# A change to a kernel

A Trainium2 kernel in Tile. Each change is traced through the code before it is run; then its result is given, and at the end why.

## The kernel

This version passes the check below. Parts that the changes do not touch are left out, as marked.

~~~python
from collections import deque
from contextlib import ExitStack
import numpy as np
import concourse.bass as bass
import concourse.tile as tile
from concourse import mybir
from concourse.masks import make_identity
from concourse._compat import with_exitstack
F32 = mybir.dt.float32
BF16 = mybir.dt.bfloat16
I32 = mybir.dt.int32
AF = mybir.ActivationFunctionType
ALU = mybir.AluOpType
AX = mybir.AxisListType
PSUM = bass.MemoryType.PSUM
P = 128
IB = 512
TB = IB // P
WB = 2 * IB
OWN = 704
# ... lines 21 to 25 left out
def adj_resnorm_d4(ctx: ExitStack, tc: tile.TileContext, x_in, xT_in, adj, adjT, w0g, w0gT, a0, w1a, b1a,
                   w1b, b1b, w2, w2T, att_src, att_dst, b2, w3s, w3n, out):
    nc = tc.nc
    N, F = x_in.shape
    NT = N // P
    NB = N // IB
    NW = N // WB
    HID = w1a.shape[2]
    HH = HID // P
    H = att_src.shape[1]
    FO = F // H
    const = ctx.enter_context(tc.tile_pool(name="const", bufs=1))
    state = ctx.enter_context(tc.tile_pool(name="state", bufs=1))
    small = ctx.enter_context(tc.tile_pool(name="small", bufs=3))
    def load_const(src, shape, name):
        t = const.tile(shape, F32, name=name)
        nc.scalar.dma_start(t, src)
        return t
    x = state.tile([P, NT, F], F32, name="x")
# ... lines 45 to 48 left out
    for g in range(NB):
        nc.scalar.dma_start(xT[:, g * IB:(g + 1) * IB], xT_in[:, g * IB:(g + 1) * IB])
    B1A = load_const(b1a, [P, HH], "B1A")
    B1B = load_const(b1b, [P, 1], "B1B")
    W2 = load_const(w2, [P, F], "W2")
    ATS = load_const(att_src.rearrange("o h f -> (h f) o"), [P, 1], "ATS")
    ATD = load_const(att_dst.rearrange("o h f -> (h f) o"), [P, 1], "ATD")
    B2R = load_const(b2.to_broadcast([P, F]), [P, F], "B2R")
    W2S = const.tile([P, F + H], F32, name="W2S")
    nc.scalar.dma_start(W2S[:, 0:F], w2T)
    W3 = const.tile([P, 2, F], F32, name="W3")
    nc.scalar.dma_start(W3[:, 0, :], w3n)
    nc.scalar.dma_start(W3[:, 1, :], w3s)
    ident = const.tile([P, P], F32, name="ident")
    make_identity(nc, ident)
    eps = const.tile([P, 1], F32, name="eps")
    nc.vector.memset(eps, LN_EPS)
    ones = const.tile([P, 1], F32, name="ones")
    nc.vector.memset(ones, 1.0)
    rdeg = const.tile([P, NT], F32, name="rdeg")
# ... lines 69 to 75 stand in the diff
    def later_constants(psum, name):
        with tc.tile_pool(name="setup", bufs=1) as pool:
            att = pool.tile([P, 2, H], F32, name="att")
            nc.vector.memset(att, 0.0)
            for h in range(H):
                hp = slice(h * FO, (h + 1) * FO)
                nc.vector.tensor_copy(att[hp, 0, h:h + 1], ATS[hp, :])
                nc.vector.tensor_copy(att[hp, 1, h:h + 1], ATD[hp, :])
            nc.vector.memset(WD, 0.0)
            pw = psum.tile([P, 2, H], F32, name=name)
            nc.tensor.matmul(pw, W2, att.rearrange("p s h -> p (s h)"), start=True, stop=True)
            nc.vector.tensor_copy(W2S[:, F:F + H], pw[:, 0, :])
            for part in range(3):
                nc.vector.tensor_copy(WD[:, 32 * part:32 * part + H], pw[:, 1, :])
            rows = pool.tile([96, H], F32, name="rows")
            nc.vector.tensor_reduce(rows, ident[0:96, :].rearrange("p (q c) -> p c q", q=4)[:, 0:H, 0:3], AX.X, ALU.add)
            nc.vector.tensor_copy(selD, rows[:, :, None].to_broadcast([96, H, P]))
            nc.vector.tensor_tensor(W3[:, 1, :], W3[:, 1, :], ident, ALU.add)
# ... lines 94 to 98 left out
    def chunk(pool, src, ib, c, name="chunk"):
        t = pool.tile([P, TB, IB], F32, name=name)
        nc.sync.dma_start(t, src[ib, c])
        return t
# ... lines 103 to 111 left out
    def normalize(r, g):
        tb = slice(g * TB, (g + 1) * TB)
        s = small.tile([P, TB], F32, name="rstd")
        nc.scalar.activation(s, mv[:, tb, 1], AF.Sqrt, bias=eps)
        nc.vector.reciprocal(s, s)
        for k in range(TB):
            nc.vector.tensor_scalar(r[:, k, :], r[:, k, :], mv[:, g * TB + k, 0:1], s[:, k:k + 1],
                                    op0=ALU.subtract, op1=ALU.mult)
    def normalize_x(g, pool, name):
        normalize(x[:, g * TB:(g + 1) * TB, :], g)
        p = transpose4(pool, name, lambda k: x[:, g * TB + k, :])
        nc.scalar.copy(xT[:, g * IB:(g + 1) * IB], p.rearrange("p k i -> p (k i)"))
    def layer0_general(ps_acc, ps_tr, ps_mm):
        nc.scalar.dma_start(xT, xT_in)
        nc.scalar.dma_start(x, x_in.rearrange("(t p) f -> p t f", p=P))
        with tc.tile_pool(name="g0", bufs=1) as l0:
            hw = state.tile([P, NT, F], F32, name="hw", tag="v")
            ep = l0.tile([P, N], F32, name="ep")
            em = l0.tile([P, N], F32, name="em")
            with tc.tile_pool(name="g0a", bufs=2) as l0a, tc.tile_pool(name="g0ld", bufs=4) as ld:
                u = l0a.tile([P, NT, 2], F32, name="u", bufs=1)
                for g in range(NB):
                    blk = slice(g * IB, (g + 1) * IB)
                    pT = ps_acc.tile([P, IB], F32, name="pacc")
                    nc.tensor.matmul(pT, W0, xT[:, blk], start=True, stop=True)
                    hwT = l0a.tile([P, IB], F32, name="hwT")
                    nc.scalar.copy(hwT, pT)
# ... lines 139 to 147 left out
                up = l0a.tile([P, NT, 2, 3], BF16, name="up", bufs=1)
                un = l0a.tile([P, NT, 2, 3], BF16, name="un", bufs=1)
# ... lines 150 to 155 left out
                sel = l0a.tile([6, 2, P], F32, name="sel", bufs=1)
                nc.vector.memset(sel, 0.0)
                nc.vector.memset(sel[0:3, 0, :], 1.0)
                nc.vector.tensor_scalar(sel[:, 1, :], sel[:, 0, :], -1.0, 1.0, op0=ALU.mult, op1=ALU.add)
                for ib in range(NB):
                    pe = ps_acc.tile([6, IB], F32, name="pacc")
                    for c in range(NB):
                        a = chunk(ld, adjT, ib, c)
# ... lines 164 to 167 left out
                        for k in range(TB):
# ... lines 169 to 171 left out
                            nc.tensor.matmul(pe, un[:, jt].rearrange("p s t -> p (s t)"), neg[:, k, :],
                                             start=False, stop=jt == NT - 1)
                    parts = l0a.tile([6, IB], F32, name="parts")
                    nc.scalar.copy(parts, pe)
                    for s, e in ((0, ep), (1, em)):
                        pb = ps_mm.tile([P, IB], F32, name="pmm")
                        nc.tensor.matmul(pb, sel[:, s, :], parts, start=True, stop=True)
                        blk = e[:, ib * IB:(ib + 1) * IB]
                        nc.scalar.copy(blk, pb)
                        nc.vector.scalar_tensor_tensor(blk, blk, ALPHA, blk, op0=ALU.mult, op1=ALU.max)
                lo = l0a.tile([P, 2], F32, name="lo", bufs=1)
# ... lines 183 to 185 left out
                for e in (ep, em):
                    nc.vector.tensor_scalar(e, e, lo[:, 0:1], GAP, op0=ALU.subtract, op1=ALU.add)
            with tc.tile_pool(name="g0r", bufs=2) as l0r:
                for t in range(NT):
                    a = l0r.tile([P, N], F32, name="arow")
                    nc.sync.dma_start(a.rearrange("p (w i) -> p w i", w=NW), adj[:, t // 2, :, t % 2, :].rearrange("w p i -> p w i"))
# ... lines 192 to 194 left out
                    nc.vector.scalar_tensor_tensor(s, a, 0.0, ep, op0=ALU.is_gt, op1=ALU.mult)
                    for h in range(4):
                        q = slice(h * N // 4, (h + 1) * N // 4)
                        sn = l0r.tile([P, N // 4], F32, name="sn")
                        nc.vector.scalar_tensor_tensor(sn, a[:, q], 0.0, em[:, q], op0=ALU.is_lt, op1=ALU.mult)
                        nc.vector.tensor_tensor_reduce(s[:, q], s[:, q], sn, 1.0, 0.0, ALU.add, ALU.max,
                                                       accum_out=mq[:, h:h + 1])
# ... lines 202 to 204 left out
                    nc.scalar.activation(s, s, AF.Exp, bias=m, accum_out=z)
                    nc.vector.reciprocal(z, z)
                    nc.vector.tensor_mul(s, s, a)
                    gT = l0r.tile([P, NT, P], F32, name="gT", bufs=1)
                    po = ps_acc.tile([P, F], F32, name="pacc")
                    for g in range(NB):
                        p = transpose4(ps_tr, "ptr", lambda k: s[:, (g * TB + k) * P:(g * TB + k + 1) * P])
                        nc.scalar.copy(gT[:, g * TB:(g + 1) * TB, :], p)
                    for jt in range(NT):
                        nc.tensor.matmul(po, gT[:, jt, :], hw[:, jt, :], start=jt == 0, stop=jt == NT - 1)
                    nc.vector.scalar_tensor_tensor(x[:, t, :], po, z, x[:, t, :], op0=ALU.mult, op1=ALU.add)
                    stats(x[:, t, :], t)
            for g in range(NB):
                normalize_x(g, ps_tr, "ptr")
    def layer0(ld, ps_acc, ps_tr, ps_mm):
        with tc.tile_pool(name="l0", bufs=1) as l0, tc.tile_pool(name="l0w", bufs=2) as l0w, \
                tc.tile_pool(name="l0k", bufs=3) as l0k, \
                tc.tile_pool(name="ps_den", bufs=2, space=PSUM) as ps_den:
            hw = state.tile([P, NT, F], F32, name="hw", tag="v")
            numT = state.tile([P, N], F32, name="numT", tag="yn")
            edges = xT
            u = l0.tile([P, NT, 2], F32, name="u")
            both = l0.tile([P, NT, 32], BF16, name="both")
            xp = l0.tile([P, NT, 32], BF16, name="xp")
# ... lines 229 to 274 left out
            def product(p, j, a, first, last):
                for k in range(TB):
                    nc.tensor.matmul(p, hw[:, j * TB + k, :], a[:, k, :], start=first and k == 0,
                                     stop=last and k == TB - 1)
# ... lines 279 to 283 left out
            def add(i, p, pe):
                for acc, part in ((numT, p), (edges, pe)):
                    blk = acc[:, i * IB:(i + 1) * IB]
# ... lines 287 to 296 left out
            for i in range(NB):
# ... lines 298 to 303 left out
                for n, j in enumerate(order):
# ... lines 305 to 309 left out
                    own = a
# ... lines 311 to 327 left out
                parts = l0w.tile([P, IB], F32, name="parts")
                nc.scalar.copy(parts, pe)
                sums = columns(parts)
                nc.vector.tensor_copy(e[:, tb], sums[:, :, 0])
                nc.vector.tensor_copy(den[:, tb], sums[:, :, 1])
                nc.vector.scalar_tensor_tensor(e[:, tb], e[:, tb], ALPHA, e[:, tb], op0=ALU.mult, op1=ALU.max)
                nc.vector.tensor_scalar(xe[:, tb], e[:, tb], -E_MAX, E_MAX, op0=ALU.max, op1=ALU.min)
                nc.scalar.activation(xe[:, tb], xe[:, tb], AF.Exp)
                nc.vector.tensor_mul(hw[:, tb, :], hw[:, tb, :], xe[:, tb][:, :, None].to_broadcast([P, TB, F]))
                split3(xp[:, tb, :], 3, xe[:, tb])
                nc.vector.tensor_copy(both[:, tb, 3:6], xp[:, tb, 3:6])
                rest = (i, p, pe, own, pos)
            last = NB * NB
            nc.vector.tensor_reduce(bad[:, last:last + 1], e, AX.X, ALU.max)
            nc.vector.tensor_scalar(bad[:, last:last + 1], bad[:, last:last + 1], E_MAX, None, op0=ALU.is_gt)
            nc.vector.tensor_reduce(bad[:, last + 1:last + 2], e, AX.X, ALU.min)
            nc.vector.tensor_scalar(bad[:, last + 1:last + 2], bad[:, last + 1:last + 2], -E_MAX, None, op0=ALU.is_lt)
            def finish(i):
                tb = slice(i * TB, (i + 1) * TB)
                nc.vector.tensor_add(den[:, tb], columns(edges[:, i * IB:(i + 1) * IB])[:, :, 1], den[:, tb])
                z = small.tile([P, TB], F32, name="z")
                nc.vector.tensor_scalar_max(z, den[:, tb], 1e-27)
                nc.vector.reciprocal(z, z)
                nc.vector.scalar_tensor_tensor(z, den[:, tb], 0.0, z, op0=ALU.is_gt, op1=ALU.mult)
                q = transpose4(ps_tr, "ptr", lambda k: numT[:, (i * TB + k) * P:(i * TB + k + 1) * P])
                for k in range(TB):
                    t = i * TB + k
                    nc.vector.scalar_tensor_tensor(x[:, t, :], q[:, k, :], z[:, k:k + 1], x[:, t, :],
                                                   op0=ALU.mult, op1=ALU.add)
                    stats(x[:, t, :], t)
                normalize_x(i, ps_tr, "ptr")
            finished = []
            todo = []
            late = [lambda: diagonal(*rest), lambda: above(NB - 3, kept[NB - 3]), lambda: above(NB - 2, kept[NB - 2])]
            late_done = [[NB - 1], [NB - 3], [NB - 2]]
            for i in range(NB - 3):
                p = None
                for j in range(i + 3, NB):
                    a = chunk(ld, adjT, i, j)
                    if p is None:
                        p = ps_acc.tile([P, IB], F32, name="pacc")
                        pe = ps_den.tile([P, IB], F32, name="pden")
                    edge_sums(pe, masks(a), j, xp, j == i + 3, j == NB - 1)
                    product(p, j, a, j == i + 3, j == NB - 1)
                    if i == 0 and j == i + 3:
                        late.pop(0)()
                        todo += late_done.pop(0)
                    elif todo:
                        finished.append(todo.pop(0))
                        finish(finished[-1])
                add(i, p, pe)
                todo.append(i)
                if late:
                    late.pop(0)()
                    todo += late_done.pop(0)
            for i in todo:
                finish(i)
                finished.append(i)
            total = small.tile([P, 2], F32, name="total")
            nc.vector.tensor_reduce(total[:, 0:1], bad, AX.X, ALU.add)
# ... lines 388 to 392 left out
    def network(usual):
        with ExitStack() as whole:
            enter = lambda **kw: whole.enter_context(tc.tile_pool(reuse_waits="tile", **kw))
            with ExitStack() as first, ExitStack() as l1h_pool:
                ps_acc, ps_tr, ps_mm = [first.enter_context(tc.tile_pool(name=n, bufs=2, space=PSUM, reuse_waits="tile"))
                                        for n in ("ps_acc", "ps_tr", "ps_mm")]
                if not usual:
                    layer0_general(ps_acc, ps_tr, ps_mm)
                    finished = list(range(NB))
                ld = enter(name="ld", bufs=5)
                if usual:
                    finished = layer0(ld, ps_acc, ps_tr, ps_mm)
                dv = state.tile([96, N], BF16, name="dv")
                l1w = enter(name="l1w", bufs=2)
                l1h = l1h_pool.enter_context(tc.tile_pool(name="l1h", bufs=1, reuse_waits="tile"))
# ... lines 408 to 411 left out
                def elu(dst, p, bias):
                    r = l1w.tile([P, IB], F32, name="elu_r")
                    n = l1w.tile([P, IB], F32, name="elu_n")
                    nc.scalar.activation(r, p, AF.Relu, bias=bias)
                    nc.vector.tensor_scalar(n, p, bias, 0.0, op0=ALU.add, op1=ALU.min)
                    nc.scalar.activation(n, n, AF.Exp)
                    nc.vector.scalar_tensor_tensor(dst, n, -1.0, r, op0=ALU.add, op1=ALU.add)
                def propagate(stationary, order=range(NB), beside=None):
                    for ib in range(NB):
                        p = ps_acc.tile([P, IB], F32, name="pacc")
                        for n, c in enumerate(order):
                            a = chunk(ld, adjT, ib, c)
                            for k in range(TB):
                                nc.tensor.matmul(p, stationary(c * TB + k), a[:, k, :], start=n == 0 and k == 0,
                                                 stop=n == NB - 1 and k == TB - 1)
                            if beside and n == 0:
                                beside(p, ib)
                        yield ib, slice(ib * IB, (ib + 1) * IB), p
                t1 = state.tile([P, NT, F], F32, name="t1", tag="yn")
# ... lines 431 to 436 left out
                for ib, blk, p in propagate(lambda jt: x[:, jt, :], finished):
                    nc.scalar.copy(t1T[:, blk], p)
                    q = transpose4(ps_tr, "ptr", lambda k: t1T[:, (ib * TB + k) * P:(ib * TB + k + 1) * P])
                    nc.vector.tensor_copy(t1[:, ib * TB:(ib + 1) * TB, :], q)
                v = state.tile([P, NT, F], F32, name="v")
                for ib, blk, p in propagate(lambda jt: t1[:, jt, :]):
                    t2T = l1w.tile([P, IB], F32, name="t2T")
                    nc.vector.scalar_tensor_tensor(t2T, p, 2.0, xT[:, blk], op0=ALU.mult, op1=ALU.subtract)
                    for hh in range(HH):
                        ph = ps_mm.tile([P, IB], F32, name="pmm")
                        for k, r in enumerate((xT[:, blk], t1T[:, blk], t2T)):
                            nc.tensor.matmul(ph, W1A[:, k, hh * P:(hh + 1) * P], r, start=k == 0, stop=k == 2)
                        elu(hT[:, hh, blk], ph, B1A[:, hh:hh + 1])
# ... lines 450 to 455 left out
                w = state.tile([P, NT, F], F32, name="w", tag="yn")
# ... lines 457 to 460 left out
                for ib, blk, p in propagate(lambda jt: v[:, jt, :], beside=times_w1):
                    lvT = l1w.tile([P, IB], F32, name="t2T")
                    nc.scalar.copy(lvT, p)
# ... lines 464 to 466 left out
                    for hh in range(HH):
                        nc.tensor.matmul(ph, wd[:, hh, :], hT[:, hh, blk], start=hh == 0, stop=hh == HH - 1)
                    nc.scalar.copy(h0T[:, blk], ph)
            ps_nd = enter(name="ps_nd", bufs=1, space=PSUM)
            ps_a = [enter(name="ps_a", bufs=1, space=PSUM)]
            ps_p = enter(name="ps_p", bufs=1, space=PSUM)
            ps_x = enter(name="ps_x", bufs=1, space=PSUM)
            hc = state.tile([P, NT, H, FO], F32, name="hc", tag="v")
            y = xT.rearrange("p (t f) -> p t f", f=F)
            first_sums = ExitStack()
            ps_first = first_sums.enter_context(tc.tile_pool(name="ps_first", bufs=1, space=PSUM, reuse_waits="tile"))
            l2w = enter(name="l2w", bufs=1)
            def block_end(ib, p):
# ... lines 480 to 487 stand in the diff
                for t in range(ib * TB, (ib + 1) * TB):
                    stats(x[:, t, :], t)
                s = small.tile([P, TB], F32, name="rstd")
                m = small.tile([P, TB], F32, name="mean")
                nc.scalar.activation(s, mv[:, tb, 1], AF.Sqrt, bias=eps)
                nc.vector.reciprocal(s, s)
                nc.vector.scalar_tensor_tensor(m, mv[:, tb, 0], -1.0, s, op0=ALU.mult, op1=ALU.mult)
                for k in range(TB):
                    r = x[:, ib * TB + k, :]
                    nc.scalar.activation(r, r, AF.Identity, bias=m[:, k:k + 1], scale=s[:, k:k + 1])
                yield
                yield
                q = transpose4(ps_x, "px", lambda k: x[:, ib * TB + k, :])
                nc.scalar.copy(xT[:, blk], q.rearrange("p k i -> p (k i)"))
                nc.gpsimd.tensor_tensor(x[:, tb, :], x[:, tb, :], B2R[:, None, :].to_broadcast([P, TB, F]), ALU.add)
                yield
                yield
                for half in range(2):
                    two = slice(ib * TB + 2 * half, ib * TB + 2 * half + 2)
                    pn = ps_x.tile([P, 2, F + H], F32, name="px")
                    for k in range(2):
                        t = ib * TB + 2 * half + k
                        nc.tensor.matmul(pn[:, k, :], xT[:, t * P:(t + 1) * P], W2S, start=True, stop=True)
                    nc.scalar.activation(cs[:, two, :], pn[:, :, F:F + H], AF.Exp, scale=0.2)
                    nc.scalar.activation(es[:, two, :], pn[:, :, F:F + H], AF.Exp, scale=0.8)
                    for k in range(2):
                        t = ib * TB + 2 * half + k
                        nc.vector.tensor_mul(hc[:, t], pn[:, k, 0:F].rearrange("p (h f) -> p h f", f=FO),
                                             cs[:, t, :][:, :, None].to_broadcast([P, H, FO]))
                    yield
            def block_targets(ib):
# ... lines 519 to 574 stand in the diff
                        self.den = self.sums.tile([P, IB], F32, name="den")
# ... lines 576 to 589 stand in the diff
                    yield
                    rd = small.tile([P, TB, 4], F32, name="rd")
                    nc.vector.reciprocal(rd, q.rearrange("p k (g f) -> p k g f", f=FO)[:, :, :, 0])
# ... lines 593 to 613 stand in the diff
                    for t in range(b * TB, (b + 1) * TB):
                        stats(x[:, t, :], t)
                    sj = s[:, j * TB:(j + 1) * TB]
                    nc.scalar.activation(sj, mv[:, b * TB:(b + 1) * TB, 1], AF.Sqrt, bias=eps)
                    yield
                    nc.vector.reciprocal(sj, sj)
                    for half in range(2):
                        q = ps_x.tile([P, 2, 2, F], F32, name="px")
                        for k in range(2):
                            nc.tensor.matmul(q[:, k].rearrange("p s f -> p (s f)"), xb[:, 2 * half + k, :],
                                             W3.rearrange("p s f -> p (s f)"), start=True, stop=True)
                        for k in range(2):
                            t = b * TB + 2 * half + k
                            scale = sj[:, 2 * half + k:2 * half + k + 1]
# ... lines 628 to 645 stand in the diff
                    if last:
                        layer3_out(ib)
                    yield True
            def layer3_out(ib):
                q = transpose4(ps_x, "px", lambda k: acc3[:, (ib * TB + k) * P:(ib * TB + k + 1) * P])
                o = l2w.tile([P, TB, F], F32, name="o", tag="tau", bufs=3)
                for k in range(TB):
                    t = ib * TB + k
                    nc.vector.scalar_tensor_tensor(o[:, k, :], q[:, k, :], rdeg[:, t:t + 1], x[:, t, :],
                                                   op0=ALU.mult, op1=ALU.add)
                    stats(o[:, k, :], t)
                normalize(o, ib)
                nc.scalar.dma_start(out[ib * IB:(ib + 1) * IB, :].rearrange("(k p) f -> p k f", p=P), o)
            acc3 = state.tile([P, N], F32, name="acc3", tag="yn")
            with tc.manual_schedule(engines={mybir.EngineType.PE, mybir.EngineType.DVE, mybir.EngineType.Activation,
                                             mybir.EngineType.Pool}):
# ... lines 662 to 675 stand in the diff
                        if r is not None or queue[0].gi_frame is not None:
# ... lines 677 to 762 stand in the diff
        network(False)
def kernel(x, adj, L0_gnn_W, L0_gnn_a, L1_gnn_W0, L1_gnn_b0, L1_gnn_W1, L1_gnn_b1, L2_gnn_weight,
           L2_gnn_att_src, L2_gnn_att_dst, L2_gnn_bias, L3_gnn_W_self, L3_gnn_W_neigh):
    import concourse.bacc as bacc
    from concourse.bass_utils import run_bass_kernel_spmd
    x, adj = np.asarray(x), np.asarray(adj)
    def blocks(v, rows, cols):
        return v.reshape(v.shape[0] // rows, rows // P, P, v.shape[1] // cols, cols).transpose(3, 0, 2, 1, 4)
    column_blocks = lambda v: np.asarray(v).reshape(-1, P).T
    host = {
        "x": x, "xT": x.T, "adj": blocks(adj, 2 * P, 2 * IB), "adjT": blocks(adj.T, IB, IB),
        "w0g": L0_gnn_W, "w0gT": np.asarray(L0_gnn_W).T, "a0": column_blocks(L0_gnn_a),
        "w1a": L1_gnn_W0, "b1a": column_blocks(L1_gnn_b0), "w1b": L1_gnn_W1, "b1b": column_blocks(L1_gnn_b1),
# ... lines 776 to 780 left out
    for name, value in host.items():
        v = np.ascontiguousarray(value)
        arrays[f"in_{name}"] = v
        args.append(nc.dram_tensor(f"in_{name}", v.shape, mybir.dt.from_np(v.dtype), kind="ExternalInput").ap())
    args.append(nc.dram_tensor("out_0", x.shape, mybir.dt.from_np(x.dtype), kind="ExternalOutput").ap())
# ... lines 786 to 789 left out
~~~

## The check

Each version is built for the chip and then run in the instruction-level simulator with its race detector on. The run must end, and the outputs must be finite and agree with the reference within bounds. A version can fail by a data race, a semaphore race, a deadlock, NaN or inf, wrong values, a read of memory that it has not written, or a refusal by the build. The simulator fills memory that was never written with NaN and refuses most reads of bytes that still belong to an earlier tile. Tile gives a tile its slot at its first write; tiles of one tag take their slots in the order in which the code first writes them, while other ready work may be reordered; a deadlock over slots is found when the kernel is built.

## Change 1, to the kernel above

~~~diff
--- before.py
+++ after.py
@@ -69,7 +69,7 @@
     mv = const.tile([P, NT, 2], F32, name="mv")
     es = const.tile([P, NT, H], F32, name="es")
     cs = const.tile([P, NT, H], F32, name="cs")
-    deg = const.tile([P, NT, NW], F32, name="deg")
+    deg = const.tile([P, NT, NW + 1], F32, name="deg")
     flag = const.tile([1, 1], I32, name="flag")
     WD = const.tile([P, 96], F32, name="WD")
     selD = const.tile([96, H, P], BF16, name="selD")
@@ -480,8 +480,14 @@
                 blk = slice(ib * IB, (ib + 1) * IB)
                 tb = slice(ib * TB, (ib + 1) * TB)
                 oT = l1w.tile([P, IB], F32, name="t2T")
+                r = l1w.tile([P, IB], F32, name="elu_r")
+                n = l1w.tile([P, IB], F32, name="elu_n")
                 nc.vector.tensor_add(oT, p, h0T[:, blk])
-                elu(oT, oT, B1B)
+                nc.vector.tensor_scalar(n, oT, B1B, 0.0, op0=ALU.add, op1=ALU.min)
+                nc.scalar.activation(n, n, AF.Exp)
+                nc.scalar.activation(r, oT, AF.Relu, bias=B1B)
+                yield
+                nc.vector.scalar_tensor_tensor(oT, n, -1.0, r, op0=ALU.add, op1=ALU.add)
                 yield
                 q = transpose4(ps_x, "px", lambda k: oT[:, k * P:(k + 1) * P])
                 nc.vector.tensor_add(x[:, tb, :], q, x[:, tb, :])
@@ -519,56 +525,77 @@
                 blk = slice(ib * IB, (ib + 1) * IB)
                 pd = ps_x.tile([96, IB], F32, name="px")
                 nc.tensor.matmul(pd, WD, xT[:, blk], start=True, stop=True)
-                d = l1w.tile([96, IB], F32, name="elu_r")
-                nc.scalar.activation(d, pd, AF.Exp, scale=-0.8)
-                nc.scalar.copy(dv[:, blk], d)
-                yield
-                yield
-                nc.vector.tensor_sub(d, d, dv[:, blk])
-                nc.scalar.copy(dv[32:64, blk], d[32:64, :])
-                nc.scalar.copy(dv[64:96, blk], d[64:96, :])
-                yield
-                nc.vector.tensor_sub(d[64:96, :], d[64:96, :], dv[64:96, blk])
-                nc.scalar.copy(dv[64:96, blk], d[64:96, :])
+                nc.scalar.activation(pd, pd, AF.Exp, scale=-0.8)
+                nc.scalar.copy(dv[:, blk], pd)
+                yield
+                yield
+                nc.vector.tensor_sub(pd, pd, dv[:, blk])
+                nc.scalar.copy(dv[32:64, blk], pd[32:64, :])
+                nc.scalar.copy(dv[64:96, blk], pd[64:96, :])
+                yield
+                nc.vector.tensor_sub(pd[64:96, :], pd[64:96, :], dv[64:96, blk])
+                nc.scalar.copy(dv[64:96, blk], pd[64:96, :])
                 yield
             def weights(nt, head, den):
                 return cs[:, nt, head:head + 1].to_broadcast([P, FO]) if den else hc[:, nt, head, :]
-            class Heads:
-                def __init__(self, mp, hp):
-                    self.mp, self.hp = mp, hp
+            class Pass:
+                def __init__(self, blocks, heads):
+                    self.blocks, self.heads = blocks, heads
+                    self.parts = [(h, b) for h in heads for b in blocks]
+                    self.wide = len(blocks) == 2
+                    self.mp, self.half = blocks[0] // 2, blocks[0] % 2
                     self.D, self.made = None, 0
-                    self.sums = ps_first if (mp, hp) == (0, 0) else ps_nd
+                    self.sums = ps_nd
                 def load(self, nt):
-                    if nt % 2 == 0:
-                        self.a2 = ld.tile([P, 2, WB], F32, name="chunk")
-                        nc.sync.dma_start(self.a2, adj[self.mp, nt // 2])
-                    a = self.a2[:, nt % 2, :]
-                    ap = ps_a[nt % len(ps_a)].tile([P, WB], F32, name="a")
-                    nc.scalar.activation(ap, a, AF.Copy, accum_out=deg[:, nt, self.mp:self.mp + 1])
+                    if self.wide:
+                        if nt % 2 == 0:
+                            self.a2 = ld.tile([P, 2, WB], F32, name="chunk")
+                            nc.sync.dma_start(self.a2, adj[self.mp, nt // 2])
+                        a = self.a2[:, nt % 2, :]
+                        ap = ps_a[nt % len(ps_a)].tile([P, WB], F32, name="a")
+                    else:
+                        if nt % 4 == 0:
+                            self.a2 = ld.tile([P, 2, WB], F32, name="chunk").rearrange("p r (t i) -> p r t i", t=2)
+                            for r in range(2):
+                                nc.sync.dma_start(self.a2[:, r], adj[self.mp, nt // 2 + r, :, :, self.half * IB:(self.half + 1) * IB])
+                        if nt % 2 == 0:
+                            self.ap2 = ps_a[nt // 2 % 2].tile([P, WB], F32, name="a").rearrange("p (t i) -> p t i", t=2)
+                        a = self.a2[:, nt // 2 % 2, nt % 2, :]
+                        ap = self.ap2[:, nt % 2, :]
+                    s = self.mp + (0 if self.wide else self.half)
+                    nc.scalar.activation(ap, a, AF.Copy, accum_out=deg[:, nt, s:s + 1])
                     return a, ap
-                def targets(self, mbs=range(2)):
+                def targets(self, parts=range(4)):
                     if self.D is None:
-                        self.D = l2w.tile([P, 2, 2, IB], F32, name="D", bufs=2)
-                    for mb in mbs:
-                        for h in range(2):
-                            d = ps_x.tile([P, IB], F32, name="px")
-                            nc.tensor.matmul(d, selD[:, 2 * self.hp + h, :],
-                                             dv[:, self.mp * WB + mb * IB:self.mp * WB + (mb + 1) * IB],
-                                             start=True, stop=True)
-                            nc.scalar.copy(self.D[:, h, mb, :], d)
-                            self.made += 1
-                            yield
+                        self.D = l2w.tile([P, 4, IB], F32, name="D", bufs=2)
+                    for q in parts:
+                        head, block = self.parts[q]
+                        d = ps_x.tile([P, IB], F32, name="px")
+                        nc.tensor.matmul(d, selD[:, head, :], dv[:, block * IB:(block + 1) * IB], start=True, stop=True)
+                        nc.scalar.copy(self.D[:, q, :], d)
+                        self.made += 1
+                        yield
                 def step(self, nt, a, ap):
                     assert self.made == 4
-                    tau = l2w.tile([P, 2, WB], F32, name="tau", bufs=3)
-                    tau2 = l2w.tile([P, 2, WB], F32, name="tau2", bufs=3)
-                    for h in range(2):
-                        nc.vector.scalar_tensor_tensor(tau[:, h, :], self.D[:, h].rearrange("p b i -> p (b i)"),
-                                                       es[:, nt, 2 * self.hp + h:2 * self.hp + h + 1], ap,
-                                                       op0=ALU.max, op1=ALU.mult)
-                    nc.vector.tensor_tensor(tau2[:, 0, 0:OWN], tau[:, 0, 0:OWN], ap[:, 0:OWN], ALU.mult)
-                    nc.gpsimd.tensor_tensor(tau2[:, 0, OWN:WB], tau[:, 0, OWN:WB], a[:, OWN:WB], ALU.mult)
-                    nc.gpsimd.tensor_tensor(tau2[:, 1, :], tau[:, 1, :], a, ALU.mult)
+                    tau = l2w.tile([P, 4, IB], F32, name="tau", bufs=3)
+                    tau2 = l2w.tile([P, 4, IB], F32, name="tau2", bufs=3)
+                    n = 2 if self.wide else 1
+                    flat = lambda t: t.rearrange("p q i -> p (q i)")
+                    for q in range(0, 4, n):
+                        head = self.parts[q][0]
+                        nc.vector.scalar_tensor_tensor(flat(tau[:, q:q + n]), flat(self.D[:, q:q + n]),
+                                                       es[:, nt, head:head + 1], ap, op0=ALU.max, op1=ALU.mult)
+                    if self.wide:
+                        t, t2 = flat(tau), flat(tau2)
+                        nc.vector.tensor_tensor(t2[:, 0:OWN], t[:, 0:OWN], ap[:, 0:OWN], ALU.mult)
+                        nc.gpsimd.tensor_tensor(t2[:, OWN:WB], t[:, OWN:WB], a[:, OWN:WB], ALU.mult)
+                        nc.gpsimd.tensor_tensor(t2[:, WB:2 * WB], t[:, WB:2 * WB], a, ALU.mult)
+                    else:
+                        own = OWN // 2
+                        rep = lambda v, q: v[:, None, :].to_broadcast([P, q, v.shape[1]])
+                        nc.vector.tensor_tensor(tau2[:, 0:2, 0:own], tau[:, 0:2, 0:own], rep(ap[:, 0:own], 2), ALU.mult)
+                        nc.gpsimd.tensor_tensor(tau2[:, 0:2, own:IB], tau[:, 0:2, own:IB], rep(a[:, own:IB], 2), ALU.mult)
+                        nc.gpsimd.tensor_tensor(tau2[:, 2:4, :], tau[:, 2:4, :], rep(a, 2), ALU.mult)
                     return tau, tau2
                 def product(self, is_den, nt, r):
                     if nt == 0 and is_den:
@@ -576,14 +603,12 @@
                     elif nt == 0:
                         self.num = self.sums.tile([P, IB], F32, name="num")
                     acc = self.den if is_den else self.num
-                    for h in range(2):
-                        for mb in range(2):
-                            q = 32 * (2 * h + mb)
-                            nc.tensor.matmul(acc[q:q + 32, :], weights(nt, 2 * self.hp + h, is_den),
-                                             r[:, h, mb * IB:(mb + 1) * IB], start=nt == 0, stop=nt == NT - 1)
+                    for q, (head, _) in enumerate(self.parts):
+                        nc.tensor.matmul(acc[32 * q:32 * q + 32, :], weights(nt, head, is_den), r[:, q, :],
+                                         start=nt == 0, stop=nt == NT - 1)
                     if nt == NT - 1:
                         if is_den:
-                            self.nd = l2w.tile([P, 2, IB], F32, name="nd")
+                            self.nd = l2w.tile([P, 2, IB], F32, name="nd", bufs=2)
                         nc.scalar.copy(self.nd[:, int(is_den), :], acc)
                 def finish(self):
                     q = transpose4(ps_x, "px", lambda k: self.nd[:, 1, k * P:(k + 1) * P])
@@ -593,21 +618,19 @@
                     yield
                     q = transpose4(ps_x, "px", lambda k: self.nd[:, 0, k * P:(k + 1) * P])
                     yield
-                    z = l2w.tile([P, TB, 2, 2, FO], F32, name="z")
-                    nc.vector.tensor_mul(z.rearrange("p k h b f -> p (k h b) f"),
-                                         q.rearrange("p k (g f) -> p (k g) f", f=FO),
+                    z = l2w.tile([P, TB, 4, FO], F32, name="z")
+                    nc.vector.tensor_mul(z.rearrange("p k q f -> p (k q) f"), q.rearrange("p k (g f) -> p (k g) f", f=FO),
                                          rd.rearrange("p k g -> p (k g)")[:, :, None].to_broadcast([P, TB * 4, FO]))
-                    for mb in range(2):
-                        xb = x[:, (2 * self.mp + mb) * TB:(2 * self.mp + mb + 1) * TB,
-                               2 * self.hp * FO:(2 * self.hp + 2) * FO].rearrange("p k (h f) -> p k h f", f=FO)
-                        eng = nc.vector if (self.mp, self.hp) == (NW - 1, H // 2 - 1) else nc.gpsimd
-                        eng.tensor_tensor(xb, z[:, :, :, mb, :], xb, ALU.add)
+                    n, f = len(self.blocks), slice(self.heads[0] * FO, (self.heads[-1] + 1) * FO)
+                    for i, b in enumerate(self.blocks):
+                        xb = x[:, b * TB:(b + 1) * TB, f].rearrange("p k (h f) -> p k h f", f=FO)
+                        eng = nc.vector if self is passes[-1] else nc.gpsimd
+                        eng.tensor_tensor(xb, z.rearrange("p k (h b) f -> p k h b f", b=n)[:, :, :, i, :], xb, ALU.add)
                     yield
-            def layer3_blocks(mp):
+            def layer3_blocks(blocks):
                 yield
                 s = small.tile([P, 2 * TB], F32, name="rstd2")
-                for j in range(2):
-                    b = 2 * mp + j
+                for j, b in enumerate(blocks):
                     q = transpose4(ps_x, "px", lambda k: x[:, b * TB + k, :])
                     xb = l2w.tile([P, TB, P], F32, name="xb", tag="z")
                     nc.scalar.copy(xb, q)
@@ -628,18 +651,18 @@
                             nc.scalar.activation(y[:, t, :], q[:, k, 0, :], AF.Copy, scale=scale)
                             nc.scalar.activation(x[:, t, :], q[:, k, 1, :], AF.Copy, scale=scale)
                         yield
-            def layer3_product(mp):
+            def layer3_product(blocks):
+                first, last = blocks[0] == 0, blocks[-1] == NB - 1
                 for ib in range(NB):
                     blk = slice(ib * IB, (ib + 1) * IB)
-                    last = mp == NW - 1
                     p = (ps_nd.tile([P, IB], F32, name="num") if last and ib % 2 else ps_p.tile([P, IB], F32, name="pp"))
-                    for c in range(2):
-                        a = chunk(ld, adjT, ib, 2 * mp + c)
+                    for c in blocks:
+                        a = chunk(ld, adjT, ib, c)
                         for k in range(TB):
-                            nc.tensor.matmul(p, y[:, (2 * mp + c) * TB + k, :], a[:, k, :],
-                                             start=c == 0 and k == 0, stop=c == 1 and k == TB - 1)
-                            yield c == 1 and k == TB - 1
-                    if mp == 0:
+                            end = c == blocks[-1] and k == TB - 1
+                            nc.tensor.matmul(p, y[:, c * TB + k, :], a[:, k, :], start=c == blocks[0] and k == 0, stop=end)
+                            yield end
+                    if first:
                         nc.scalar.copy(acc3[:, blk], p)
                     else:
                         nc.vector.tensor_add(acc3[:, blk], p, acc3[:, blk])
@@ -662,14 +685,13 @@
                 chains = deque()
                 pieces = deque()
                 behind = deque()
-                passes = [Heads(mp, hp) for mp in range(NW) for hp in range(H // 2)]
+                passes = [Pass([2 * mp, 2 * mp + 1], [2 * hp, 2 * hp + 1]) for mp in range(NW - 1) for hp in range(H // 2)]
+                passes += [Pass([b], list(range(H))) for b in range(NB - 2, NB)]
+                passes[0].sums = ps_first
                 held = NT - 2 * TB
-                todo = deque((heads, nt) for nt in range(held) for heads in passes[0:2])
-                todo += [(heads, nt) for heads in passes[0:2] for nt in range(held, NT)]
-                todo += [(heads, nt) for heads in passes[2:] for nt in range(NT)]
-                steps = len(todo)
+                todo = deque((p, nt) for nt in range(NT) for p in passes[0:2])
+                todo += [(p, nt) for p in passes[2:] for nt in range(NT)]
                 ahead = passes[0].load(0)
-                credit = 0.0
                 def one(queue):
                     while queue:
                         r = next(queue[0], None)
@@ -677,86 +699,101 @@
                             return r
                         queue.popleft()
                     return True
-                def start_product(mp):
-                    pieces.append(layer3_product(mp))
+                def start_product(blocks):
+                    pieces.append(layer3_product(blocks))
                     return
                     yield
-                def products():
-                    if len(behind) > 1:
-                        heads, nt, tau, _ = behind[-2]
-                        heads.product(True, nt, tau)
-                    if len(behind) > 2:
-                        heads, nt, _, tau2 = behind.popleft()
-                        heads.product(False, nt, tau2)
-                        if nt == NT - 1:
-                            if heads is passes[0]:
-                                first_sums.close()
-                                ps_a.append(enter(name="ps_a2", bufs=1, space=PSUM))
-                            chains.append(heads.finish())
-                            if heads.hp == H // 2 - 1:
-                                chains.append(layer3_blocks(heads.mp))
-                                chains.append(start_product(heads.mp))
                 def step():
                     nonlocal ahead
-                    heads, nt = todo.popleft()
-                    tau, tau2 = heads.step(nt, *ahead)
+                    this, nt = todo.popleft()
+                    tau, tau2 = this.step(nt, *ahead)
                     if nt == NT - 1:
-                        later = passes.index(heads) + 2
+                        later = passes.index(this) + 2
                         if later < len(passes):
                             chains.append(passes[later].targets())
-                    if todo and not (todo[0][1] == nt and heads is passes[0]):
+                    if todo and not (todo[0][1] == nt and this is passes[0]):
                         ahead = todo[0][0].load(todo[0][1])
-                    behind.append((heads, nt, tau, tau2))
-                    products()
-                ready = 0
+                    behind.append((this, nt, tau, tau2))
+                def num(this, nt, tau2):
+                    this.product(False, nt, tau2)
+                    if nt == NT - 1 and this is not passes[-1]:
+                        if this is passes[0]:
+                            first_sums.close()
+                            ps_a.append(enter(name="ps_a2", bufs=1, space=PSUM))
+                        chains.append(this.finish())
+                        if this.heads[-1] == H - 1:
+                            chains.append(layer3_blocks(this.blocks))
+                            chains.append(start_product(this.blocks))
+                def products():
+                    if len(behind) > 2:
+                        this, nt, _, tau2 = behind.popleft()
+                        num(this, nt, tau2)
+                    for this, nt, tau, _ in behind:
+                        this.product(True, nt, tau)
+                    this, nt, _, tau2 = behind.popleft()
+                    num(this, nt, tau2)
                 for ib in range(NB):
                     early = ib == 1
                     p = ps_nd.tile([P, IB], F32, name="num") if early else ps_p.tile([P, IB], F32, name="pp")
+                    ready = 0
                     for c in range(NB):
                         a = chunk(ld, adjT, ib, c)
                         for k in range(TB):
                             nc.tensor.matmul(p, w[:, c * TB + k, :], a[:, k, :], start=c == 0 and k == 0,
                                              stop=c == NB - 1 and k == TB - 1)
-                            if (c, k) == (NB - 1, TB - 1):
-                                chains.append(block_end(ib, p))
-                                if ib < NB - 1:
-                                    chains.append(block_targets(ib))
-                                if ib < 2:
-                                    chains += [heads.targets([ib]) for heads in passes[0:2]]
-                            if k % 2:
+                            if k % 2 and (c, k) != (NB - 1, TB - 1):
                                 one(chains)
-                        if c == 3:
-                            ready = ib * TB
-                        for _ in range(int(ib > 2 or (ib, c) == (2, NB - 1)) + int(ib > 2 and c == NB - 1)):
-                            if todo[0][1] < min(ready, held):
-                                step()
+                        ready = (ib if c >= 3 else ib - 1) * TB
+                        end = c == NB - 1
+                        if end:
+                            chains.append(block_end(ib, p))
+                            if ib < NB - 1:
+                                chains.append(block_targets(ib))
+                            if ib < 2:
+                                chains += [this.targets(range(ib, 4, 2)) for this in passes[0:2]]
+                        steps = ib >= 2 and end or ib > 2 and c % 2 or ib > 4 and c == 4
+                        if steps and todo[0][1] < min(ready, held):
+                            step()
+                            if end:
+                                one(chains)
+                            step()
+                            products()
+                        elif end:
+                            one(chains)
                 while chains:
+                    one(chains)
+                    step()
                     one(chains)
                     one(chains)
                     step()
+                    products()
                 chains.append(block_targets(NB - 1))
+                credit = 0.0
                 while todo:
+                    one(chains)
                     step()
-                    credit = min(credit + 1.3, 2.0) if pieces else 0.0
-                    while credit >= 1.0:
+                    if todo[0][0] is passes[1] and todo[0][1] == NT - 1:
+                        for _ in range(4):
+                            one(chains)
+                    one(chains)
+                    step()
+                    products()
+                    credit = min(credit + 2.67, 4.0) if pieces else 0.0
+                    while credit >= 1.0 and pieces:
                         credit -= 1.0
                         if one(pieces):
                             credit = 0.0
-                    one(chains)
-                heads, nt, _, tau2 = behind.popleft()
-                heads.product(False, nt, tau2)
-                heads, nt, tau, tau2 = behind.popleft()
-                heads.product(True, nt, tau)
-                heads.product(False, nt, tau2)
+                this, nt, _, tau2 = behind.popleft()
+                num(this, nt, tau2)
                 nc.vector.tensor_reduce(rdeg, deg, AX.X, ALU.add)
                 nc.vector.tensor_scalar_max(rdeg, rdeg, 1.0)
                 nc.vector.reciprocal(rdeg, rdeg)
-                for chain in (heads.finish(), layer3_blocks(NW - 1)):
+                for chain in (this.finish(), layer3_blocks(this.blocks)):
                     for _ in chain:
                         one(pieces)
                 while pieces:
                     one(pieces)
-            for _ in layer3_product(NW - 1):
+            for _ in layer3_product(this.blocks):
                 pass
     network(True)
     with tc.If(nc.values_load(flag[0:1, 0:1], min_val=0, max_val=P) != 0):
~~~

### Trace

1. Hunks in order.
- `deg` gains one column.
- `block_end` inlines the elu (`elu_r`, `elu_n`) with one more yield.
- `block_targets` works in place in PSUM `pd` (tag `px`), not in SBUF `d`.
- `Heads` becomes `Pass`, with wide (two blocks, two heads) and narrow (one block, four heads) forms. This alters `load`, `targets`, `step` and `product`; `nd` gets `bufs=2`.
- `finish` indexes z as q=(h b). `layer3_blocks` and `layer3_product` take block lists.
- The driver runs two steps, then `products()`, with new counts of `one(chains)`.

2. Sizes. N is not printed. H=4 and FO=32 follow from the 32-row products and from `WD`. The test `ib > 4 and c == 4` needs NB of at least 6. Take NB=8, NT=32, NW=4 and test it against the counts in step 4.

3. `deg`: do all five columns get written? Wide passes use mp 0, 1, 2. Block 6 gives mp=3, half=0, s=3; block 7 gives s=4. Every nt is loaded for each s, so the reduce over `AX.X` sees columns 0 to 4 written, each covering distinct adjacency columns.

4. Slot of `pp` (one bank, bufs=1): is the old p read before the next ib's first matmul?
- `block_end` has 8 yields, `block_targets` 4, and the two `targets(range(ib,4,2))` have 2 each, so 16 for ib 0 and 1.
- Calls: one at the end of ib, then two per c except the last, 2·8−1=15. That is 16 exactly.
- At the end of ib=1 the call pops the spent generator and enters `block_end(1)`. The same holds at ib=2. Later ib need only 12.
- So `nc.vector.tensor_add(oT, p, h0T[:, blk])` always stands before the next `pp` matmul. The exact count supports NB=8; with NB=6 it would fall short (12 calls).

5. `ready`: at ib=3, c=1, `ready` is 8, blocks 0 and 1, and nt=1 is taken. By the end of c=3 there have been 1+8=9 calls, past yield 8 of `block_end(ib-1)`, so `ib*TB` is justified. Pairs taken are 1 (ib=2), 4, 4, 5, 5, 5, which is 24 = `held`. `while chains` has block_end(7) with seven yields left and takes nt=24, 25 and 26, which need only block 6. From nt=28 block 7 is ready. `assert self.made == 4` holds at the end of ib=2, since all 16 calls of ib=1's chain have passed.

6. Handover at nt=31. `block_targets(7)` ends during nt=27 and 28. `step(passes[0],31)` appends `passes[2].targets()`; four calls make its four parts before `passes[2].step(0)`. Its D takes pass 0's slot, whose last read is already emitted. `passes[3]` follows likewise, with a whole pass in between. Later passes have 32 calls against about 20 to 24 chain yields, so made is 4 each time and `layer3_blocks([6])` is complete before the loop ends.

7. `products()`. First pair: behind=[A0,B0], den A0, den B0, num A0, B0 left. Middle: [B0,A1,B1], num B0, den A1, den B1, num A1. Each product comes once, in nt order. tau2 has three live tiles against bufs=3, tau two. At the end A31 closes `ps_first` after both its copies; then [B31,C0,C1] runs num B31 before den C0 and num C0, so the `ps_nd` slots are free. Pass 0 and pass 1 hold nd together, which bufs=2 covers. The last behind entry is passes[-1] with nt=31, finished after the loop; its den went in the last pair.

8. `ps_a`: 2 banks, plus ps_nd 2, ps_p 1, ps_x 1, ps_first 2, makes 8; `ps_a2` replaces ps_first. `passes[2].load(0)` precedes `ps_a2` and uses `ps_a[0 % 1]`; nt=1 uses the new pool. Narrow: tile `nt // 2 % 2`, halves by `nt % 2`. Pass 6 load(0) takes pool 0 after nt=30's last read; load(2) takes pool 1. No slot cycle appears.

9. Narrow load indices: `adj[mp, nt//2 + r, :, :, half*IB:...]` is [P,2,IB] and so is `self.a2[:, r]`. For nt=6, a2 was loaded at 4 with row blocks 2 and 3; `nt // 2 % 2` = 1 and `nt % 2` = 0 pick row block 3, tile 0, which is node tile 6. nt=31 picks row block 15, tile 1. Correct.

10. Narrow arithmetic: D[:, q] is head q. tau2 covers 0:352 on DVE and 352:512 on Pool for q 0 and 1, and q 2 and 3 on Pool, so nothing is unwritten. Pool reads `a` in SBUF, never `ap`, as the Trainium skill's PSUM page demands; DVE has one PSUM input. `acc[32*q:...]` puts four groups in four quadrants of one bank, which that page gives as independent for `first_mm`.

11. `finish`: wide q=2h+b matches `(h b)` with b=2; narrow b=1 gives [P,TB,4,FO] against x's 128 columns. z and xb share a tag but run in one queue.

12. `block_targets` in PSUM: fp32 writes, one PSUM input beside bf16 `dv`, starts at 32 and 64. The three-part split is unchanged. pd holds the only `px` slot over yields; does another px user slip between? Chains run head first, `step()` and the main matmuls use none, and pieces reach `layer3_out` only with `last`, after all chains. Closed.

13. Layer 3: [0,1], [2,3], [4,5], [6] go through pieces in order, then [7] after `while pieces`. `first` holds only for [0,1], which copies; the rest add. `start` and `end` fit one block. `last` uses num after pass 7's copy.

14. SBUF: nd adds 4096 B and deg 128 B. Visible at the l2w stage: x, xT, v, yn 65536; dv 8192; ld 40960; l1w's three tags 12288; l2w 16384+24576+24576+8192+2048=75776. Sum 202752. Printed constants are about 6600 and small about 800, giving about 210150 against about 212992 (the skill's 208 KiB). The homes of `h0T` and the weights are left out, so this cannot be closed. It is near the limit; a separate h0T would already have broken the earlier version.

15. Weighing. No ordering, index or legality fault was found. The riskiest new access is the long-held `px` tile, closed by the head-first `queue[0]` in `one`. What remains open is space for the second nd. The forecast is a pass, with a refusal for space as the main alternative.

Verdict before the run: it passes the check (chance of passing: 77 in 100).

### Result

The version passed the check.

## Why change 1 passed

A near version deadlocked:

~~~text
DeadlockException: Deadlock detected!
Tile nd_5687 (needed by I-5688, InstTensorCopy from kernel.py::612) is waiting for a slot of tag 'nd' (without tag= or offset=, a tile's tag is its name) of pool 'l2w' (bufs=1); all of that tag's slots are held by nd_5681.
Tile chunk_5897 (needed by I-5898, InstDMACopy from kernel.py::553) is waiting for a slot of tag 'chunk' (without tag= or offset=, a tile's tag is its name) of pool 'ld' (bufs=5); all of that tag's slots are held by chunk_5669, chunk_5721, chunk_5766, chunk_5809, chunk_5854.
[cut]
~~~

From that version to this one:

~~~diff
--- before.py
+++ after.py
@@ -609,5 +609,5 @@
                     if nt == NT - 1:
                         if is_den:
-                            self.nd = l2w.tile([P, 2, IB], F32, name="nd")
+                            self.nd = l2w.tile([P, 2, IB], F32, name="nd", bufs=2)
                         nc.scalar.copy(self.nd[:, int(is_den), :], acc)
                 def finish(self):
@@ -656,8 +656,5 @@
                 for ib in range(NB):
                     blk = slice(ib * IB, (ib + 1) * IB)
-                    if ib % 2 and len(blocks) == 1:
-                        p = ps_nd.tile([P, IB], F32, name="num") if last else ps_x.tile([P, IB], F32, name="px")
-                    else:
-                        p = ps_p.tile([P, IB], F32, name="pp")
+                    p = (ps_nd.tile([P, IB], F32, name="num") if last and ib % 2 else ps_p.tile([P, IB], F32, name="pp"))
                     for c in blocks:
                         a = chunk(ld, adjT, ib, c)
~~~

The tight point is the handover at nt=31. `products()` pops `num` of the older entry, then runs `this.product(True, nt, tau)` for both remaining entries before `num` of the first. With passes 0 and 1 interleaved, the denominator of pass 0 writes its `nd`, and the denominator of pass 1 writes a second `nd`. Only then does pass 0 write half 0 of its own tile, and `finish` reads it later still. Both tiles are live at once, and `bufs=2` gives each a slot.

The near version had one slot. Its message says `nd_5687`, needed by the copy I-5688, waits while `nd_5681` holds the slot. The four matmuls of one `product` call fit between those numbers, so the pair is likely the denominator copies of passes 0 and 1. The holder can be released only after its numerator copy and `finish`, both written behind the waiting copy under `tc.manual_schedule` with Activation among its engines. That order closes a circle. The five held `chunk` tiles likely wait for readers queued behind it.

The deciding rule comes from the message and the code: a tag's new tile needs a free slot at its first write. Tile found the deadlock while building, so no program reached a chip.

The trace in hindsight. The forecast was right. Step 7 decided it: passes 0 and 1 "hold nd together, which bufs=2 covers". It did not follow the circle that one slot makes.

Step 6 is false in "about 20 to 24 chain yields". The printed yields give `targets` 4, `finish` 4 and `layer3_blocks` 7 for two blocks. The fullest pass after the handover therefore has 4+4+4+7=19, and later ones at most 15. The conclusion against 32 calls stands.

Recounted and right: 16 calls in step 4, 24 pairs in step 5, 8 banks in step 8 and 202752 bytes in step 14.

Step 2 inferred NB=8. Step 14 left the home of `h0T` open because its lines are left out; the pass settles that space suffices.

To carry over. When a change interleaves two passes and reorders their products, count the tiles of each tag between first write and last read across both passes. Compare that count with `bufs` at the handover, where one pass's second write comes after the other's first.
